# Preparation phase reordered: the layer-1 value projection goes ahead of the boundary-pick product, with new job numbers, a new home for the one-hot pick buffer, and the Vector engine's takes rearranged

A Trainium2 kernel in raw Bass, reviewed for correctness before it was run.

## The reference

~~~python
import numpy as np
import jax
import jax.numpy as jnp
def _softmax(x, axis=-1):
    return jax.nn.softmax(x, axis=axis)
def _gelu(x):
    return jax.nn.gelu(x, approximate=True)
def _silu(x):
    return jax.nn.silu(x)
def _sigmoid(x):
    return jax.nn.sigmoid(x)
def _layernorm(x, axis=-1, eps=1e-05):
    m = jnp.mean(x, axis=axis, keepdims=True)
    v = jnp.var(x, axis=axis, keepdims=True)
    return (x - m) / jnp.sqrt(v + eps)
def _scatter_add(tgt, idx, src, axis=0):
    return tgt.at[idx].add(src)
def _segment_sum(src, seg, n):
    return jax.ops.segment_sum(src, seg, n)
kernel_name = 'mk_xattn_seq_d2_seqx_r2_52002c'
def setup_inputs(seed: int=0):
    np.random.seed(seed)
    _w = jnp.asarray
    def _rec_inputs():
        import jax
        import jax.numpy as jnp
        _rk = jax.random.key(seed)
        x = -0.0005207 + 1.001 * jax.random.normal(jax.random.fold_in(_rk, 1), (2, 2048, 512), jnp.float32)
        _lenS = 2048 - jax.random.randint(jax.random.fold_in(_rk, 7), (2,), 0, max(1, 2048 // 4) + 1, jnp.int32)
        _lenS2 = 77 - jax.random.randint(jax.random.fold_in(_rk, 8), (2,), 0, max(1, 77 // 4) + 1, jnp.int32)
        _ctx_1024P = jax.random.normal(jax.random.fold_in(_rk, 11), (2, 16, 512), jnp.float32)
        _ctx_1024c = jax.random.dirichlet(jax.random.fold_in(_rk, 511), 0.3 * jnp.ones((16,), jnp.float32), (2, 77))
        _ctx_1024t = jnp.einsum('bsk,bkd->bsd', _ctx_1024c, _ctx_1024P)
        _ctx_1024t = _ctx_1024t * jax.lax.rsqrt(jnp.mean(jnp.square(_ctx_1024t)) + 1e-12) * 0.953939
        ctx_1024 = 4.13588e-05 + 0.999923 * (_ctx_1024t + 0.3 * jax.random.normal(jax.random.fold_in(_rk, 611), (2, 77, 512), jnp.float32))
        itok_S_0_4092 = jax.random.randint(jax.random.fold_in(_rk, 12), (2048,), 0, 4093, jnp.int32)
        return (x, ctx_1024, itok_S_0_4092)
    x, ctx_1024, itok_S_0_4092 = _rec_inputs()
    def _L0_xattn_setup():
        import jax, jax.numpy as jnp
        import numpy as np
        B, Q, K, D, H = (2, 512, 2048, 512, 16)
        DH = D // H
        LN_EPS = 1e-05
        def char_aware_mask(wb, cb, q_len, k_len):
            ws, we = (wb[:-1], wb[1:])
            nW = ws.shape[0]
            cs = cb[ws]
            ce = cb[we - 1]
            q = jnp.arange(q_len)
            i = jnp.clip(jnp.searchsorted(wb, q, side='right') - 1, 0, nW - 1)
            valid = (q >= ws[i]) & (q < we[i])
            j = jnp.arange(k_len)[None, :]
            in_char = (j >= cs[i][:, None]) & (j < ce[i][:, None])
            ps = ws[jnp.maximum(i - 1, 0)]
            in_prev = (i > 0)[:, None] & (j >= ps[:, None]) & (j < ws[i][:, None])
            ns = we[i]
            ne = wb[jnp.minimum(i + 2, nW)]
            in_next = (i < nW - 1)[:, None] & (j >= ns[:, None]) & (j < ne[:, None])
            return (valid[:, None] & (in_char | in_prev | in_next)).astype(jnp.float32)
        key = jax.random.key(seed)
        ks = jax.random.split(key, 10)
        queries = jax.random.normal(ks[0], (B, Q, D), jnp.float32)
        keys = jax.random.normal(ks[1], (B, K, D), jnp.float32)
        values = jax.random.normal(ks[2], (B, K, D), jnp.float32)
        word_boundaries = jnp.arange(0, Q + 1, 8, dtype=jnp.int32)
        char_boundaries = jnp.sort(jax.random.randint(ks[3], (Q,), 0, K + 1, dtype=jnp.int32))
        s = 0.02
        ln_gamma = jnp.ones((D,), jnp.float32)
        ln_beta = jnp.zeros((D,), jnp.float32)
        in_proj_w = jax.random.normal(ks[4], (3 * D, D), jnp.float32) * s
        in_proj_b = jnp.zeros((3 * D,), jnp.float32)
        out_w = jax.random.normal(ks[5], (D, D), jnp.float32) * s
        out_b = jnp.zeros((D,), jnp.float32)
        return dict(queries=queries, keys=keys, values=values, word_boundaries=word_boundaries, char_boundaries=char_boundaries, ln_gamma=ln_gamma, ln_beta=ln_beta, in_proj_w=in_proj_w, in_proj_b=in_proj_b, out_w=out_w, out_b=out_b)
    _L0_xattn_all = _L0_xattn_setup()
    _L0_xattn_in = {k: v for k, v in _L0_xattn_all.items() if k in ('word_boundaries', 'ln_gamma', 'ln_beta', 'in_proj_w', 'in_proj_b', 'out_w', 'out_b')}
    del _L0_xattn_all
    def _L1_xattn_setup():
        import jax, jax.numpy as jnp
        import numpy as np
        MODEL_DIM = 512
        NUM_HEADS = 8
        B, L = (16, 1024)
        key = jax.random.key(seed)
        ks = jax.random.split(key, 12)
        s = 1.0 / np.sqrt(MODEL_DIM)
        d = MODEL_DIM
        return {'query': jax.random.normal(ks[0], (B, L, d), jnp.float32), 'key_': jax.random.normal(ks[1], (B, L, d), jnp.float32), 'value': jax.random.normal(ks[2], (B, L, d), jnp.float32), 'Wq': jax.random.uniform(ks[3], (d, d), jnp.float32, -s, s), 'bq': jax.random.uniform(ks[4], (d,), jnp.float32, -s, s), 'Wk': jax.random.uniform(ks[5], (d, d), jnp.float32, -s, s), 'bk': jax.random.uniform(ks[6], (d,), jnp.float32, -s, s), 'Wv': jax.random.uniform(ks[7], (d, d), jnp.float32, -s, s), 'bv': jax.random.uniform(ks[8], (d,), jnp.float32, -s, s), 'Wo': jax.random.uniform(ks[9], (d, d), jnp.float32, -s, s), 'bo': jax.random.uniform(ks[10], (d,), jnp.float32, -s, s)}
    _L1_xattn_all = _L1_xattn_setup()
    _L1_xattn_in = {k: v for k, v in _L1_xattn_all.items() if k in ('Wq', 'bq', 'Wk', 'bk', 'Wv', 'bv', 'Wo', 'bo')}
    del _L1_xattn_all
    return {'x': x, 'ctx_1024': ctx_1024, 'itok_S_0_4092': itok_S_0_4092, 'L0_xattn_word_boundaries': _L0_xattn_in['word_boundaries'], 'L0_xattn_ln_gamma': _L0_xattn_in['ln_gamma'], 'L0_xattn_ln_beta': _L0_xattn_in['ln_beta'], 'L0_xattn_in_proj_w': _L0_xattn_in['in_proj_w'], 'L0_xattn_in_proj_b': _L0_xattn_in['in_proj_b'], 'L0_xattn_out_w': _L0_xattn_in['out_w'], 'L0_xattn_out_b': _L0_xattn_in['out_b'], 'L1_xattn_Wq': _L1_xattn_in['Wq'], 'L1_xattn_bq': _L1_xattn_in['bq'], 'L1_xattn_Wk': _L1_xattn_in['Wk'], 'L1_xattn_bk': _L1_xattn_in['bk'], 'L1_xattn_Wv': _L1_xattn_in['Wv'], 'L1_xattn_bv': _L1_xattn_in['bv'], 'L1_xattn_Wo': _L1_xattn_in['Wo'], 'L1_xattn_bo': _L1_xattn_in['bo']}
def reference(x, ctx_1024, itok_S_0_4092, L0_xattn_word_boundaries, L0_xattn_ln_gamma, L0_xattn_ln_beta, L0_xattn_in_proj_w, L0_xattn_in_proj_b, L0_xattn_out_w, L0_xattn_out_b, L1_xattn_Wq, L1_xattn_bq, L1_xattn_Wk, L1_xattn_bk, L1_xattn_Wv, L1_xattn_bv, L1_xattn_Wo, L1_xattn_bo):
    import jax
    import jax.numpy as jnp
    def _L0_xattn_ref(queries, keys, values, word_boundaries, char_boundaries, ln_gamma, ln_beta, in_proj_w, in_proj_b, out_w, out_b):
        import jax, jax.numpy as jnp
        import numpy as np
        B, Q, K, D, H = (2, 512, 2048, 512, 16)
        DH = D // H
        LN_EPS = 1e-05
        def char_aware_mask(wb, cb, q_len, k_len):
            ws, we = (wb[:-1], wb[1:])
            nW = ws.shape[0]
            cs = cb[ws]
            ce = cb[we - 1]
            q = jnp.arange(q_len)
            i = jnp.clip(jnp.searchsorted(wb, q, side='right') - 1, 0, nW - 1)
            valid = (q >= ws[i]) & (q < we[i])
            j = jnp.arange(k_len)[None, :]
            in_char = (j >= cs[i][:, None]) & (j < ce[i][:, None])
            ps = ws[jnp.maximum(i - 1, 0)]
            in_prev = (i > 0)[:, None] & (j >= ps[:, None]) & (j < ws[i][:, None])
            ns = we[i]
            ne = wb[jnp.minimum(i + 2, nW)]
            in_next = (i < nW - 1)[:, None] & (j >= ns[:, None]) & (j < ne[:, None])
            return (valid[:, None] & (in_char | in_prev | in_next)).astype(jnp.float32)
        b, q_len, d = queries.shape
        k_len = keys.shape[1]
        mask = char_aware_mask(word_boundaries, char_boundaries, q_len, k_len)
        mu = jnp.mean(queries, axis=-1, keepdims=True)
        var = jnp.var(queries, axis=-1, keepdims=True)
        x = (queries - mu) * jax.lax.rsqrt(var + LN_EPS) * ln_gamma + ln_beta
        wq, wk, wv = jnp.split(in_proj_w, 3, axis=0)
        bq, bk, bv = jnp.split(in_proj_b, 3)
        qh = (x @ wq.T + bq).reshape(b, q_len, H, DH)
        kh = (keys @ wk.T + bk).reshape(b, k_len, H, DH)
        vh = (values @ wv.T + bv).reshape(b, k_len, H, DH)
        scale = 1.0 / jnp.sqrt(jnp.asarray(DH, queries.dtype))
        scores = jnp.einsum('bqhd,bkhd->bhqk', qh * scale, kh) + mask[None, None]
        attn = jax.nn.softmax(scores, axis=-1)
        ctx = jnp.einsum('bhqk,bkhd->bqhd', attn, vh).reshape(b, q_len, d)
        out = ctx @ out_w.T + out_b
        return queries + out
    def _L1_xattn_ref(query, key_, value, Wq, bq, Wk, bk, Wv, bv, Wo, bo):
        import jax, jax.numpy as jnp
        import numpy as np
        MODEL_DIM = 512
        NUM_HEADS = 8
        B, L = (16, 1024)
        residual = query
        q = jnp.einsum('bld,de->ble', query, Wq) + bq
        k = jnp.einsum('bld,de->ble', key_, Wk) + bk
        v = jnp.einsum('bld,de->ble', value, Wv) + bv
        scale = (MODEL_DIM // NUM_HEADS) ** (-0.5)
        attn = jnp.einsum('bqd,bkd->bqk', q, k) * scale
        attn = jax.nn.softmax(attn, axis=-1)
        ctx = jnp.einsum('bqk,bkd->bqd', attn, v)
        out = jnp.einsum('bld,de->ble', ctx, Wo) + bo
        return residual + out
    x = _L0_xattn_ref(x, ctx_1024, ctx_1024, L0_xattn_word_boundaries, itok_S_0_4092, L0_xattn_ln_gamma, L0_xattn_ln_beta, L0_xattn_in_proj_w, L0_xattn_in_proj_b, L0_xattn_out_w, L0_xattn_out_b)
    x = _L1_xattn_ref(x, ctx_1024, ctx_1024, L1_xattn_Wq, L1_xattn_bq, L1_xattn_Wk, L1_xattn_bk, L1_xattn_Wv, L1_xattn_bv, L1_xattn_Wo, L1_xattn_bo)
    return x
_drawn_inputs = setup_inputs
def setup_inputs(seed=0):
    import zlib
    import numpy as np
    out = dict(_drawn_inputs(seed))
    spreads = {'L0_xattn_ln_gamma': (1.0, 0.6),
     'L0_xattn_ln_beta': (0.0, 0.8),
     'L0_xattn_in_proj_b': (0.0, 0.1),
     'L0_xattn_out_b': (0.0, 0.1)}
    factors = {'L1_xattn_bq': 8.0, 'L1_xattn_bk': 8.0, 'L1_xattn_bv': 4.008}
    for name, (base, spread) in spreads.items():
        noise = np.random.default_rng([zlib.crc32(name.encode()), seed]).standard_normal(out[name].shape)
        drawn = base * np.exp(spread * noise) if base else spread * noise
        out[name] = jnp.asarray(drawn.astype(out[name].dtype))
    for name, factor in factors.items():
        out[name] = (out[name] * factor).astype(out[name].dtype)
    return out
~~~

## The kernel before

This version passed the check below.

Parts that the change does not touch are left out, as marked.

~~~python
from contextlib import ExitStack
import concourse.bass as bass
from concourse import mybir
ALU = mybir.AluOpType
ACT = mybir.ActivationFunctionType
AX = mybir.AxisListType
F32 = mybir.dt.float32
F32R = mybir.dt.float32r
F16 = mybir.dt.float16
BF16 = mybir.dt.bfloat16
I32 = mybir.dt.int32
P = 128
EPS = 1e-5
def two_cross_attentions(
    nc: bass.Bass,
    x: bass.AP,
    ctx_in: bass.AP,
    char_bounds: bass.AP,
    word_bounds: bass.AP,
    gamma: bass.AP,
    beta: bass.AP,
    w_in: bass.AP,
# ... lines 23 to 34 left out
):
    B, S, D = x.shape
    J = ctx_in.shape[1]
    H = 16
    DH = D // H
    KT = D // P
    HPT = P // DH
    W = word_bounds.shape[0] - 1
    T = 512
    SUB = T // P
    QT = S // T
    NT = B * QT
    NCB = char_bounds.shape[0]
    CC = NCB // P
    SCALE0 = float(DH) ** -0.5
    SCALE1 = float(D // 8) ** -0.5
    GJ = HPT * J
    BJ = B * J
    NV = 9
    AHEAD = 2
    NPROB = HPT + AHEAD
    assert B == 2 and D == 512 and J <= 77 and W == 64 and CC == 16 and DH == 32
    x_t = x.rearrange("b (q s p) d -> b q p s d", s=SUB, p=P)
    out_t = out.rearrange("b (q s p) d -> b q p s d", s=SUB, p=P)
    with ExitStack() as ctx:
        def sem(name):
            return ctx.enter_context(nc.semaphore(name))
        def keep(name, shape, dt):
            return ctx.enter_context(nc.sbuf_tensor(name, shape, dt))
# ... lines 64 to 74 left out
        vw1_lo = keep("vw1_lo", [J + 2, B, D], F32R)
        m_hi = keep("m_hi", [P, KT, B, J], F32R)
        m_lo = keep("m_lo", [P, KT, B, J], F32R)
        w2_hi = keep("w2_hi", [P, KT, B, J], F32R)
        w2_lo = keep("w2_lo", [P, KT, B, J], F32R)
# ... lines 80 to 82 left out
        q_bias = keep("q_bias", [P, KT], F32)
        bv_cols = keep("bv_cols", [P, KT], F32)
        tok = keep("tok", [W, T], F16)
        wlo = keep("wlo", [W, 1], F32)
        whi = keep("whi", [W, 1], F32)
        banks = ctx.enter_context(nc.psum_tensor("banks", [P, 8, 512], F32))
        bank = [banks[:, i, :] for i in range(8)]
        xs = [keep(f"x{i}", [P, SUB, D], F32) for i in range(2)]
        att = keep("att", [P, 2, T], F32)
        stats = keep("stats", [P, SUB, 6], F32)
        mean = [keep(f"mean{i}", [P, SUB], F32) for i in range(2)]
        mdiff = keep("mdiff", [P, SUB], F32)
        veps = keep("veps", [P, SUB], F32)
        mhalf = keep("mhalf", [P, SUB], F32)
        rstd = keep("rstd", [P, SUB], F32)
        std = [keep(f"std{i}", [P, SUB], F32) for i in range(2)]
        with ExitStack() as prep:
            def tmp(name, shape, dt):
                return prep.enter_context(nc.sbuf_tensor(name, shape, dt))
            ones = tmp("ones", [P, P], F32)
            vcols = tmp("vcols", [P, NV * KT], F32)
            w_in_sb = tmp("w_in_sb", [P, 3 * KT, D], F32)
            wo1_sb = w_in_sb[:, 0:KT, :]
            wk1_sb = w_in_sb[:, KT:2 * KT, :]
            w_out_sb = tmp("w_out_sb", [P, KT, D], F32)
            wq1_sb = tmp("wq1_sb", [P, KT, D], F32)
            wv1_sb = tmp("wv1_sb", [P, KT, D], F32)
            wT1 = tmp("wT1", [P, KT, D], F32)
            vw1 = wT1[0:J + 2, 0:B, :]
            ctx_sb = tmp("ctx_sb", [J, B, D], F32)
            bq1_cols = tmp("bq1_cols", [P, KT], F32)
            kT = tmp("kT", [P, KT, B, J], F32)
            kT_hi = tmp("kT_hi", [P, KT, B, J], F32R)
            kT_lo = tmp("kT_lo", [P, KT, B, J], F32R)
            vwT = kT[:, :, :, :].rearrange("p k b j -> p k (b j)")
            k1T = tmp("k1T", [P, KT, BJ], F32)
            m_f = tmp("m_f", [P, KT, B, J], F32)
            with ExitStack() as early:
                pick = early.enter_context(nc.sbuf_tensor("pick", [P, CC, 2 * W], BF16))
            v1T = tmp("v1T", [P, KT, BJ], F32)
            w2_f = tmp("w2_f", [P, KT, B, J], F32)
            vrows = tmp("vrows", [NV * KT, P], F32)
            gs = tmp("gs", [P, KT], F32)
            cb_i = tmp("cb_i", [CC, P], I32)
            cb_f = tmp("cb_f", [CC, P], F32)
            cb_c = tmp("cb_c", [P, CC], BF16)
            wb_i = tmp("wb_i", [P, W + 1], I32)
            wb32 = tmp("wb32", [P, W + 1], F32)
            widx = tmp("widx", [P, 2 * W], F32)
            widx2 = tmp("widx2", [P, 2 * W], F32)
            kcol = tmp("kcol", [P, CC], F32)
            wcol_i = tmp("wcol_i", [W, 4], I32)
            wcol = tmp("wcol", [W, 4], F32)
            ce_cs = tmp("ce_cs", [P, 1], F32)
            act_mark = tmp("act_mark", [P, 1], F32)
            beta_rows = tmp("beta_rows", [P, D], F32)
            p1ones = tmp("p1ones", [P, 2], F32)
            dve_mark = tmp("dve_mark", [P, 1], F32)
            cend = tmp("cend", [W, 1], F32)
            ge = tmp("ge", [W, 3, J], F32)
            rng = tmp("rng", [W, 3, J], F32)
            wT0 = tmp("wT0", [P, KT, D], F32)
            ctxT0 = tmp("ctxT0", [P, KT, BJ], F32)
            v0T = tmp("v0T", [P, KT, BJ], F32)
        with ExitStack() as last_only:
            rd_last = last_only.enter_context(nc.sbuf_tensor("rd_last", [P, 2, T], F32))
        zT_hi = keep("zT_hi", [P, KT, T], F32R)
        zT_lo = keep("zT_lo", [P, KT, T], F32R)
# ... lines 151 to 154 left out
        with ExitStack() as heads_only:
            prob = heads_only.enter_context(nc.sbuf_tensor("prob", [J, NPROB, T], F32))
# ... lines 157 to 165 left out
        with ExitStack() as z_only:
            z = z_only.enter_context(nc.sbuf_tensor("z", [P, SUB, D], F32))
# ... lines 168 to 183 left out
        s_wv = sem("s_wv")
        s_w1 = [sem(f"s_w1_{i}") for i in range(5)]
        s_bias1 = sem("s_bias1")
        s_kstack = sem("s_kstack")
# ... lines 188 to 193 left out
        gs_ready = sem("gs_ready")
        hi_done = sem("hi_done")
        wo_split = sem("wo_split")
        prep_lo = sem("prep_lo")
        qb_step = sem("qb_step")
        qb_step2 = sem("qb_step2")
# ... lines 200 to 233 left out
        rd_ready = sem("rd_ready")
        onehot_ready = sem("onehot_ready")
        scores_done = sem("scores_done")
        prob_ready = sem("prob_ready")
        group_used = sem("group_used")
        att_ready = sem("att_ready")
        atthi_ready = sem("atthi_ready")
        attlo_ready = sem("attlo_ready")
        s1a_done = sem("s1a_done")
        s1a_ready = sem("s1a_ready")
        s1_turned = sem("s1_turned")
        nmax1_ready = sem("nmax1_ready")
        e1_ready = sem("e1_ready")
        p1_ready = sem("p1_ready")
        p1_turned = sem("p1_turned")
        p1Thi_ready = sem("p1Thi_ready")
        p1Tlo_ready = sem("p1Tlo_ready")
        out_done = sem("out_done")
        out_ready = sem("out_ready")
        def at(t, per, c):
            return t * per + c
        JCTX = 0
        JWK = JCTX + 2
        JV = JWK + KT
        JK = JV + 1
        JWQ = JK + KT
        JWQ1 = JWQ + KT
        JK1 = JWQ1 + KT
        JM = JK1 + KT
        JP = JM + KT
        JV1 = JP + 1
        JWO = JV1 + KT
        JVWT = JWO + KT
        JVW = JVWT + KT
        JW2 = JVW + B
        JCOL = JW2 + KT
        JC = JCOL + 1
        JWV = JC + 1
        NJ = JWV + KT
        assert JV % 2 == 0
        ACT_JOBS = (NJ + 1) // 2
        NCONST = 8 + KT + 2 * B
        SCORE_BANKS = [(0, 1, 7)[h % 3] for h in range(H - HPT)] + [0, 1] * (HPT // 2)
        TURN_BANKS = (7, 7, 0, 1)
        MAX_BANKS = (2, 7, 0, 1)
        V_BQ, V_BK, V_GAMMA, V_BETA, V_BOUT, V_BQ1, V_BK1, V_BV1, V_BV = range(NV)
        def taken(eng, n):
            if n % 2 == 0:
                eng.wait_ge(act_took, n // 2 + 1)
            else:
                eng.wait_ge(dve_took, n // 2 + 1)
        def vcol(v, k):
            return vcols[:, v * KT + k:v * KT + k + 1]
        block = ctx.enter_context(nc.Block())
        @block.sync
        def _(sp):
            w_in_v = w_in.rearrange("(t p) d -> p t d", p=P)
            def rows(dst, src, signal):
                sp.dma_start(dst[:, :, :], src.rearrange("(t p) d -> p t d", p=P)).then_inc(signal, 16)
            sp.dma_start(ctx_sb[:, :, :], ctx_in.rearrange("b j d -> j b d")).then_inc(s_ctx, 16)
            sp.dma_start(w_in_sb[:, KT:2 * KT, :], w_in_v[:, KT:2 * KT, :]).then_inc(s_wk, 16)
            vecs = [b_in[0:D], b_in[D:2 * D], gamma, beta, b_out, bq1, bk1, bv1, b_in[2 * D:3 * D]]
# ... lines 296 to 299 left out
            sp.dma_start(beta_rows[:, :], beta.rearrange("(o d) -> o d", o=1).broadcast_to([P, D])).then_inc(s_wq, 16)
            rows(wq1_sb, wq1, s_w1[0])
            wb = word_bounds.rearrange("(w o) -> w o", o=1)
            with nc.allow_non_contiguous_dma(reason="65 word boundaries, one per partition"):
                for dst, src in (((0, W, 0), (0, W)), ((0, W, 1), (1, W + 1)),
                                 ((0, 1, 2), (0, 1)), ((1, W, 2), (0, W - 1)),
# ... lines 306 to 308 left out
            sp.wait_ge(job_done, JWK + KT)
            rows(wk1_sb, wk1, s_w1[1])
            for sub in range(SUB):
                sp.dma_start(xs[0][:, sub, :], x_t[0, 0, :, sub]).then_inc(x_loaded[0][sub], 16)
            rows(wv1_sb, wv1, s_w1[2])
            rows(w_out_sb, w_out, s_w1[3])
            sp.wait_ge(job_done, JWQ + KT)
            sp.wait_ge(qb_step, KT)
            rows(wo1_sb, wo1, s_w1[4])
            sp.dma_start(w_in_sb[:, 2 * KT:3 * KT, :], w_in_v[:, 2 * KT:3 * KT, :]).then_inc(s_wv, 16)
            sp.wait_ge(k_split, 1)
            for slot, src in enumerate((kT_hi, kT_hi, kT_lo)):
                for a in range(HPT):
                    for b in range(B):
                        sp.dma_start(kstack[DH * slot:DH * (slot + 1), b, a::HPT, :].bitcast(F32),
                                     src[DH * a:DH * (a + 1), :, b, :].bitcast(F32)).then_inc(s_kstack, 16)
            sp.wait_ge(job_done, JM + KT)
            for b in range(B):
                sp.dma_start(vw1[J:J + 1, b, :], bo1.rearrange("(o d) -> o d", o=1)).then_inc(s_bias1, 16)
# ... lines 328 to 355 left out
            def tile(t, q, s, more=True, loads=True):
# ... lines 357 to 360 left out
                if loads:
                    load(t, q + 1, s)
            with sp.Fori(0, QT - 1) as i:
                for s in range(2):
                    tile(2 * i + s, i, s)
# ... lines 366 to 370 left out
        def _(pool):
# ... lines 372 to 389 left out
            ready(pool.iota(tok[:, :], pattern=[[1, T]], base=0, channel_multiplier=0,
                      allow_small_or_imprecise_dtypes=True))
            ready(pool.iota(kcol[:, :], pattern=[[P, CC]], base=0, channel_multiplier=1,
                      allow_small_or_imprecise_dtypes=True))
            pool.memset(mhalf[:, :], -0.5).then_inc(pads_ready, 1)
# ... lines 395 to 413 left out
            pool.wait_ge(pads_ready, 2)
            with pool.Fori(0, NT - 1) as t:
                root(t + 1)
                for g in range(KT - 1):
                    pool.wait_ge(atthi_ready, at(t, KT, g + 1))
                    pool.tensor_tensor(attT_lo[:, g, :], att[:, g % 2, :], attT_hi[:, g, :],
                                       ALU.subtract).then_inc(attlo_ready, 1)
        @block.tensor
        def _(pe):
# ... lines 423 to 426 left out
            def turn_weight(n0, src, row0, k):
# ... lines 428 to 430 left out
                last.then_inc(job_done, 1)
            def product(n, terms, shape):
                b = job(n)
                for i, (l, r) in enumerate(terms):
                    last = pe.matmul(b[0:shape[0], 0:shape[1]], l, r, start=i == 0, stop=i == len(terms) - 1)
                last.then_inc(job_done, 1)
            def mf(k):
                return m_f[:, k, :, :].rearrange("p b j -> p (b j)")
            pe.wait_ge(const_ready, 1)
            pe.wait_ge(s_ctx, 16)
            for n in range(2):
                b = job(JCTX + n)
                for kk in range(2):
                    for bb in range(B):
                        k = 2 * n + kk
                        last = pe.transpose(b[:, kk * BJ + bb * J:kk * BJ + (bb + 1) * J],
                                            ctx_sb[:, bb, k * P:(k + 1) * P], ident[0:J, 0:J])
                last.then_inc(job_done, 1)
            pe.wait_ge(s_wk, 16)
            for k in range(KT):
                turn_weight(JWK, w_in_sb, KT, k)
            pe.wait_ge(s_vec, 16 * (NV + 1))
            b = job(JV)
            pe.wait_ge(cb_ready, 1)
            pe.transpose(b[:, 0:NV * KT], vrows[:, :], ident[0:NV * KT, 0:NV * KT])
            pe.transpose(b[:, NV * KT:NV * KT + CC], cb_f[:, :], ident[0:CC, 0:CC]).then_inc(job_done, 1)
            for n in (JWK + 3, JWK + 2, JCTX, JCTX + 1):
                taken(pe, n)
            for m in range(KT):
                product(JK + m, [(wT1[:, k, m * P:(m + 1) * P], ctxT0[:, k, :]) for k in range(KT)], (P, BJ))
            pe.wait_ge(s_wq, 32)
            for k in range(KT):
                turn_weight(JWQ, w_in_sb, 0, k)
            pe.wait_ge(s_w1[0], 16)
            for k in range(KT):
                turn_weight(JWQ1, wq1_sb, 0, k)
            pe.wait_ge(s_w1[1], 16)
            for m in range(KT):
                product(JK1 + m, [(wk1_sb[:, k, m * P:(m + 1) * P], ctxT0[:, k, :]) for k in range(KT)], (P, BJ))
            taken(pe, JV)
            taken(pe, JK1 + 3)
            taken(pe, JK1 + 2)
            for m in range(KT):
                product(JM + m, [(wT1[:, k, m * P:(m + 1) * P], k1T[:, k, :]) for k in range(KT)], (P, BJ))
            pe.wait_ge(pick_ready, CC)
            b = job(JP)
            for c in range(CC):
                last = pe.matmul(b[:, 0:1], pick[:, c, :], cb_c[:, c:c + 1], start=c == 0, stop=c == CC - 1)
            last.then_inc(job_done, 1)
            pe.wait_ge(s_w1[2], 16)
            for m in range(KT):
                product(JV1 + m, [(wv1_sb[:, k, m * P:(m + 1) * P], ctxT0[:, k, :]) for k in range(KT)], (P, BJ))
            pe.wait_ge(s_w1[3], 16)
            for k in range(KT):
                turn_weight(JWO, w_out_sb, 0, k)
            taken(pe, JV1 + 3)
            taken(pe, JV1 + 2)
            pe.wait_ge(s_w1[4], 16)
            for m in range(KT):
                product(JVWT + m, [(wo1_sb[:, k, m * P:(m + 1) * P], v1T[:, k, :]) for k in range(KT)], (P, BJ))
            for m in range(KT):
                taken(pe, JVWT + m)
            for bb in range(B):
                b = job(JVW + bb)
                for k in range(KT):
                    last = pe.transpose(b[0:J, k * P:(k + 1) * P], vwT[:, k, bb * J:(bb + 1) * J], ident[:, :])
                last.then_inc(job_done, 1)
            taken(pe, JM + 3)
            taken(pe, JM + 2)
            for m in range(KT):
                product(JW2 + m, [(w_out_sb[:, k, m * P:(m + 1) * P], mf(k)) for k in range(KT)], (P, BJ))
            pe.wait_ge(const_ready, 2)
            product(JCOL, [(ones[:, :], mf(k)) for k in range(KT)], (P, BJ))
            pe.wait_ge(bq1_ready, 1)
            b = job(JC)
            for bb in range(B):
                for k in range(KT):
                    pe.matmul(b[0:J, bb:bb + 1], m_f[:, k, bb, :], vcol(V_BOUT, k), start=k == 0, stop=False)
                for k in range(KT):
                    last = pe.matmul(b[0:J, bb:bb + 1], k1T[:, k, bb * J:(bb + 1) * J], bq1_cols[:, k:k + 1],
                                     start=False, stop=k == KT - 1)
# ... lines 512 to 536 left out
            kd = (kdiag_hi, kdiag_lo)
            mm = (m_hi, m_lo)
            w2 = (w2_hi, w2_lo)
            def project_q(t, s, t_prev=None):
# ... lines 541 to 644 left out
            def v0_transposed(m):
                for k in range(KT):
                    last = pe.matmul(bank[3 + m][:, 0:BJ], wT0[:, k, m * P:(m + 1) * P], ctxT0[:, k, :],
                                     start=k == 0, stop=k == KT - 1)
                last.then_inc(v0T_done, 1)
# ... lines 650 to 674 left out
            def tile(t, q, s, more=True):
# ... lines 676 to 724 left out
                second_out(t, s, 3)
            with pe.Fori(0, QT - 1) as i:
                for s in range(2):
                    tile(2 * i + s, i, s)
            tile(NT - 2, QT - 1, 0)
            tile(NT - 1, QT - 1, 1, more=False)
        def takes(n):
            b = bank[n % 8]
            for j0, dst in ((JWQ, wT0), (JWK, wT1), (JWV, wT0), (JWO, wT0), (JWQ1, wT1)):
                if j0 <= n < j0 + KT:
                    return dst[:, n - j0, :], b[:, :], None, None
            if JCTX <= n < JCTX + 2:
                k = 2 * (n - JCTX)
                return ctxT0[:, k:k + 2, :].rearrange("p k j -> p (k j)"), b[:, 0:2 * BJ], None, None
            if JVW <= n < JVW + B:
                return vw1[0:J, n - JVW, :], b[0:J, :], None, None
            for j0, dst, v, f in ((JK, kT, V_BK, None), (JK1, k1T, V_BK1, None), (JV1, v1T, V_BV1, None),
                                  (JM, m_f, None, SCALE1), (JW2, w2_f, None, None), (JVWT, vwT, None, None)):
                if j0 <= n < j0 + KT:
                    d = dst[:, n - j0]
                    if len(d.shape) == 3:
                        d = d.rearrange("p b j -> p (b j)")
                    return d, b[:, 0:BJ], None if v is None else vcol(v, n - j0), f
            if n == JCOL:
                return colm[:, :, :].rearrange("p b j -> p (b j)"), b[:, 0:BJ], None, None
            if n == JC:
                return c_col[:, :], b[0:J, 0:B], None, None
            if n == JP:
                return ce_cs[:, :], b[:, 0:1], None, None
        @block.scalar
        def _(act):
            def take(n):
                act.wait_ge(job_done, n + 1)
                if n == JV:
                    b = bank[JV % 8]
                    act.activation(cb_c[:, :], b[:, NV * KT:NV * KT + CC], ACT.Copy).then_inc(cb_ready, 1)
                    act.activation(vcols[:, :], b[:, 0:NV * KT], ACT.Copy).then_inc(act_took, 1)
                    return
                dst, src, bias, factor = takes(n)
                if bias is not None:
                    taken(act, JV)
                    act.activation(dst, src, ACT.Identity, bias=bias).then_inc(act_took, 1)
                else:
                    act.activation(dst, src, ACT.Copy, scale=1.0 if factor is None else factor)\
                       .then_inc(act_took, 1)
            def take_all(j0, j1):
                for n in range(j0 + j0 % 2, j1, 2):
                    take(n)
            take_all(JCTX, JWQ)
            for n in range(JK, JK + KT):
                taken(act, n)
            act.activation(kT_hi[:, :, :, :], kT[:, :, :, :], ACT.Copy).then_inc(hi_done, 1)
            take_all(JWQ, JWQ1)
            act.wait_ge(gs_ready, 1)
            for k in range(KT):
                taken(act, JWQ + k)
                act.activation(wqT_hi[:, k, :], wT0[:, k, :], ACT.Copy, scale=gs[:, k:k + 1]).then_inc(hi_done, 1)
            take_all(JWQ1, JK1)
            act.wait_ge(const_ready, 4)
            act.wait_ge(hi_done, 1)
            for b in range(B):
                for a in range(HPT):
                    rows = slice(DH * a, DH * (a + 1))
                    act.activation(kdiag_hi[rows, b, :, a * J:(a + 1) * J], kT_hi[rows, :, b, :], ACT.Copy)\
                       .then_inc(kdiag_done, 1)
            take_all(JK1, JP)
            for n in range(JM, JM + KT):
                taken(act, n)
            act.activation(m_hi[:, :, :, :], m_f[:, :, :, :], ACT.Copy).then_inc(hi_done, 1)
            take_all(JP, JWO)
            act.wait_ge(wq_split, KT)
            take_all(JWO, JVWT)
            act.wait_ge(k_split, 1)
            take_all(JVWT, JVW)
            for k in range(KT):
                taken(act, JWO + k)
                act.activation(woT_hi[:, k, :], wT0[:, k, :], ACT.Copy).then_inc(hi_done, 1)
            take_all(JVW, JW2)
            taken(act, JVW)
            taken(act, JVW + 1)
            act.wait_ge(s_bias1, 16 * 2 * B)
            act.activation(vw1_hi[:, :, :], vw1, ACT.Copy).then_inc(hi_done, 1)
            take_all(JW2, JCOL)
            for n in range(JW2, JW2 + KT):
                taken(act, n)
            act.activation(w2_hi[:, :, :, :], w2_f[:, :, :, :], ACT.Copy).then_inc(hi_done, 1)
            take_all(JCOL, JWV)
            act.wait_ge(wo_split, KT)
            take_all(JWV, NJ)
            act.wait_ge(act_took, ACT_JOBS)
            act.wait_ge(hi_done, 2 * KT + 4)
            act.activation(act_mark[:, :], vcols[:, 0:1], ACT.Copy).then_inc(act_prepared, 1)
            def z_high(t, sub):
                act.wait_ge(z_turned, at(t, SUB, sub + 1))
                act.activation(zT_hi[:, :, sub * P:(sub + 1) * P],
                               bank[TURN_BANKS[sub]][:, :].rearrange("p (k c) -> p k c", k=KT), ACT.Copy).then_inc(zhi_ready, 1)
            def q_high(t, s, before=None):
                for m in range(KT):
                    if before is not None and m >= 2:
# ... lines 824 to 841 left out
            for m in range(0, KT, 2):
                act.wait_ge(v0T_done, m + 1)
                act.activation(v0T[:, m, :], bank[3 + m][:, 0:BJ], ACT.Identity, bias=bv_cols[:, m:m + 1])\
                   .then_inc(v0T_ready, 1)
            act.wait_ge(v0_done, 1)
            act.activation(v0[:, 0, :], bank[3][0:J, :], ACT.Copy).then_inc(v0_ready, 1)
            def tile(t, s, more=True):
# ... lines 849 to 875 left out
                act.activation(p1T_hi[:, :], bank[7][0:J + 2, :], ACT.Copy).then_inc(p1Thi_ready, 1)
            with act.Fori(0, QT - 1) as i:
                for s in range(2):
                    tile(2 * i + s, s)
# ... lines 880 to 882 left out
        def _(dve):
# ... lines 884 to 910 left out
            def normalise(t, q, s):
# ... lines 912 to 918 left out
                count(dve.tensor_tensor(mean[s][:, :], even[:, :, 1], odd[:, :, 1], ALU.add))
                count(dve.tensor_tensor(mdiff[:, :], even[:, :, 1], odd[:, :, 1], ALU.subtract))
                own(dve.tensor_tensor(veps[:, :], even[:, :, 2], odd[:, :, 2], ALU.add))
                count(dve.tensor_scalar(mean[s][:, :], mean[s][:, :], 0.5, None, ALU.mult))
# ... lines 923 to 928 left out
            def z_part(t, s, sub, dst=None):
                dve.tensor_scalar(z[:, sub, :] if dst is None else dst, xs[s][:, sub, :], mean[s][:, sub:sub + 1], rstd[:, sub:sub + 1],
                                  ALU.subtract, ALU.mult).then_inc(z_ready, 1)
            def z_low(t, sub):
                dve.wait_ge(zhi_ready, at(t, SUB, sub + 1))
                part = slice(sub * P, (sub + 1) * P)
                dve.tensor_tensor(zT_lo[:, :, part], bank[TURN_BANKS[sub]][:, :].rearrange("p (k c) -> p k c", k=KT),
                                  zT_hi[:, :, part], ALU.subtract).then_inc(zlo_ready, 1)
            def q_low(t, m):
                dve.wait_ge(qhi_ready, at(t, KT, m + 1))
                dve.scalar_tensor_tensor(out=q_lo[:, m, :], in0=bank[m % 3][:, :], scalar=q_bias[:, m:m + 1],
                                         in1=q_hi[:, m, :], op0=ALU.add, op1=ALU.subtract).then_inc(qlo_ready, 1)
            def take_max(t, us=range(SUB * KT)):
                for u in us:
# ... lines 943 to 947 left out
            def split_max(t):
                dve.wait_ge(max_taken, at(t, SUB * KT, SUB * KT))
                own(dve.tensor_copy(mx_hr, mx))
                own(dve.tensor_copy(mx2[:, :, 0:H], mx_hr))
                dve.tensor_tensor(mx2[:, :, H:2 * H], mx, mx_hr, ALU.subtract).then_inc(mx_ready, 1)
            def one_hot():
                own(dve.tensor_scalar(begun[:, :], tok[:, :], wlo[:, :], None, ALU.is_ge))
# ... lines 955 to 973 left out
            def att_low(t, g):
                dve.wait_ge(atthi_ready, at(t, KT, g + 1))
                dve.tensor_tensor(attT_lo[:, g, :], att[:, g % 2, :], attT_hi[:, g, :],
                                  ALU.subtract).then_inc(attlo_ready, 1)
            def take_all(j0, j1):
                for n in range(j0 + 1 - j0 % 2, j1, 2):
                    take(n)
            def pick_chunks(c0, c1):
                for c in range(c0, c1):
                    dve.tensor_scalar(pick[:, c, :], widx[:, :], kcol[:, c:c + 1], None, ALU.is_equal)\
                       .then_inc(pick_ready, 1)
            take_all(JCTX, JV)
            dve.wait_ge(s_vec, 16 * (NV + 1))
            dve.tensor_scalar(cb_f[:, :], cb_i[:, :], 0, J, ALU.max, ALU.min).then_inc(cb_ready, 1)
            taken(dve, JV)
            dve.tensor_copy(bv_cols[:, :], vcols[:, V_BV * KT:(V_BV + 1) * KT]).then_inc(prep_lo, 1)
            dve.tensor_scalar(gs[:, :], vcols[:, V_GAMMA * KT:(V_GAMMA + 1) * KT], SCALE0, None,
                              ALU.mult).then_inc(gs_ready, 1)
            dve.wait_ge(s_wq, 32)
            for m in range(KT):
                dve.tensor_tensor(att[:, m % 2, :], w_in_sb[:, m, :], beta_rows[:, :], ALU.mult).then_inc(qb_step, 1)
                if m % 2:
                    take(JK + m - JK % 2)
                    dve.wait_ge(qb_step, m + 1)
                    dve.tensor_reduce(q_bias[:, m - 1:m + 1], att[:, :, :], AX.X, ALU.add).then_inc(qb_step2, 1)
                    dve.wait_ge(qb_step2, m // 2 + 1)
            link(dve.tensor_tensor(q_bias[:, :], q_bias[:, :], vcols[:, V_BQ * KT:(V_BQ + 1) * KT], ALU.add))
            link(dve.tensor_scalar(q_bias[:, :], q_bias[:, :], SCALE0, None, ALU.mult))
            dve.wait_ge(hi_done, 1)
            dve.tensor_tensor(kT_lo[:, :, :, :], kT[:, :, :, :], kT_hi[:, :, :, :], ALU.subtract).then_inc(k_split, 1)
            take_all(JWQ, JWQ1)
            dve.wait_ge(gs_ready, 1)
            for k in range(KT):
                dve.wait_ge(hi_done, 2 + k)
                dve.scalar_tensor_tensor(out=wqT_lo[:, k, :], in0=wT0[:, k, :], scalar=gs[:, k:k + 1],
                                         in1=wqT_hi[:, k, :], op0=ALU.mult, op1=ALU.subtract).then_inc(wq_split, 1)
            dve.wait_ge(const_ready, 6)
            dve.wait_ge(s_word, 16 * 7)
            link(dve.tensor_copy(wb32[:, :], wb_i[:, :]))
            dve.tensor_copy(widx[:, 0:W], wb32[:, 0:W])
            link(dve.tensor_scalar(widx[:, W:2 * W], wb32[:, 1:W + 1], 1.0, None, ALU.subtract))
            link(dve.tensor_scalar(widx2[:, :], widx[:, :], 0.0, float(NCB), ALU.is_lt, ALU.mult))
            link(dve.tensor_tensor(widx2[:, :], widx2[:, :], widx[:, :], ALU.add))
            link(dve.tensor_scalar(widx[:, :], widx2[:, :], 0.0, float(NCB - 1), ALU.max, ALU.min))
            take_all(JWQ1, JK1)
            take_all(JK1, JM)
            pick_chunks(0, CC)
            dve.tensor_scalar(bq1_cols[:, :], vcols[:, V_BQ1 * KT:(V_BQ1 + 1) * KT], SCALE1, None, ALU.mult)\
               .then_inc(bq1_ready, 1)
            normalise(0, 0, 0)
            z_part(0, 0, 0, att[:, 0, :])
            z_part(0, 0, 1, att[:, 1, :])
            take_all(JM, JP)
            dve.wait_ge(hi_done, KT + 2)
            dve.tensor_tensor(m_lo[:, :, :, :], m_f[:, :, :, :], m_hi[:, :, :, :], ALU.subtract).then_inc(prep_lo, 1)
            dve.wait_ge(const_ready, 4)
            dve.wait_ge(k_split, 1)
            for b in range(B):
                for a in range(HPT):
                    rows = slice(DH * a, DH * (a + 1))
                    dve.tensor_copy(kdiag_lo[rows, b, :, a * J:(a + 1) * J], kT_lo[rows, :, b, :])\
                       .then_inc(kdiag_done, 1)
            take_all(JP, JWO)
            take_all(JWO, JVW)
            for k in range(KT):
                dve.wait_ge(hi_done, KT + 3 + k)
                dve.tensor_tensor(woT_lo[:, k, :], wT0[:, k, :], woT_hi[:, k, :], ALU.subtract).then_inc(wo_split, 1)
            take_all(JVW, JW2)
            link(dve.tensor_copy(wcol[:, :], wcol_i[:, :]))
            taken(dve, JP)
            link(dve.tensor_copy(cend[:, :], ce_cs[W:2 * W, :]))
            link(dve.tensor_copy(wlo[:, :], wcol[:, 0:1]))
            link(dve.tensor_copy(whi[:, :], wcol[:, 1:2]))
            bounds = ((ce_cs[0:W, :], cend[:, :]), (wcol[:, 2:3], wcol[:, 0:1]), (wcol[:, 1:2], wcol[:, 3:4]))
            for r, (lo, hi) in enumerate(bounds):
                link(dve.tensor_scalar(ge[:, r, :], tok[:, 0:J], lo, None, ALU.is_ge))
                link(dve.scalar_tensor_tensor(out=rng[:, r, :], in0=tok[:, 0:J], scalar=hi, in1=ge[:, r, :],
                                              op0=ALU.is_lt, op1=ALU.mult))
            link(dve.tensor_tensor(rng[:, 0, :], rng[:, 0, :], rng[:, 1, :], ALU.max))
            link(dve.tensor_tensor(rng[:, 0, :], rng[:, 0, :], rng[:, 2, :], ALU.max))
            dve.tensor_copy(maskw[0:W, :], rng[:, 0, :]).then_inc(prep_lo, 1)
            dve.wait_ge(hi_done, 2 * KT + 3)
            dve.tensor_tensor(vw1_lo[:, :, :], vw1, vw1_hi[:, :, :], ALU.subtract).then_inc(prep_lo, 1)
            take_all(JW2, JCOL)
            dve.wait_ge(hi_done, 2 * KT + 4)
            dve.tensor_tensor(w2_lo[:, :, :, :], w2_f[:, :, :, :], w2_hi[:, :, :, :], ALU.subtract).then_inc(prep_lo, 1)
            take_all(JCOL, NJ)
            dve.wait_ge(prep_lo, 5)
            dve.wait_ge(kdiag_done, 2 * B * HPT)
            dve.wait_ge(wo_split, KT)
            dve.wait_ge(dve_took, NJ - ACT_JOBS)
            dve.memset(p1ones[:, :], 1.0).then_inc(out_ready, SUB)
# ... lines 1066 to 1080 left out
            for m in range(1, KT, 2):
                dve.wait_ge(v0T_done, m + 1)
                dve.tensor_scalar(v0T[:, m, :], bank[3 + m][:, 0:BJ], bv_cols[:, m:m + 1], None, ALU.add)\
                   .then_inc(v0T_ready, 1)
            dve.wait_ge(v0_done, 2)
# ... lines 1086 to 1088 left out
            NSTEP = 2 * (SUB + 6 + 1 + 2 * SUB + 1 + SUB + 2 + KT) + 3
            def tile(t, q, s, more=True):
# ... lines 1091 to 1110 left out
                if more:
# ... lines 1112 to 1116 left out
                    if s == 1:
                        own(dve.tensor_scalar(wlo[:, :], wlo[:, :], float(T), None, ALU.subtract))
                        own(dve.tensor_scalar(whi[:, :], whi[:, :], float(T), None, ALU.subtract))
                        one_hot()
                own_all([dve.tensor_scalar(sc1b[:, sub, :], colm[:, s, :], mean[s][:, sub:sub + 1], None, ALU.mult)
# ... lines 1122 to 1137 left out
                dve.wait_ge(p1Thi_ready, at(t, 1, 1))
                dve.tensor_tensor(p1T_lo[:, :], bank[7][0:J + 2, :], p1T_hi[:, :], ALU.subtract)\
                   .then_inc(p1Tlo_ready, 1)
                for sub in range(SUB):
                    dve.wait_ge(out_done, at(t, SUB, sub + 1))
                    dve.tensor_tensor(xs[s][:, sub, :], bank[3 + sub][:, :], xs[s][:, sub, :],
                                      ALU.add).then_inc(out_ready, 1)
            with dve.Fori(0, QT - 1) as i:
                base[0] = i * NSTEP + first
                cnt[0] = 0
# ... lines 1148 to 1154 left out
_INS = ["x", "ctx_1024", "itok_S_0_4092", "L0_xattn_word_boundaries", "L0_xattn_ln_gamma", "L0_xattn_ln_beta",
# ... lines 1156 to 1158 left out
def kernel(**inputs):
    import numpy as _np
    import concourse.bacc as _bacc
    from concourse import mybir as _mybir
    from concourse.bass_utils import run_bass_kernel_spmd as _run
    nc = _bacc.Bacc("TRN2", target_bir_lowering=False, num_devices=1)
    arrays, args = {}, []
    for name in _INS:
        a = _np.ascontiguousarray(inputs[name])
        arrays[f"in_{name}_dram"] = a
        args.append(nc.dram_tensor(f"in_{name}_dram", a.shape, _mybir.dt.from_np(a.dtype), kind="ExternalInput").ap())
    shape = tuple(inputs["x"].shape)
    args.append(nc.dram_tensor("out_0_dram", shape, _mybir.dt.float32, kind="ExternalOutput").ap())
# ... lines 1172 to 1175 left out
~~~

## The change

The change keeps the tensor engine supplied during preparation. The four layer-1 value products need only `wv1_sb` and `ctxT0`, so they now run before the product that waits for the sixteen `pick` chunks. `pick` leaves the space of `v1T`, which is now written earlier, and takes the space of `ctx_sb`, which is finished once the context is transposed. The Vector engine empties the `JWQ1`, `JK1`, `JM` and `JV1` banks earlier and does the first tile's normalisation afterwards.

~~~diff
--- before.py
+++ after.py
@@ -108,18 +108,18 @@
             wq1_sb = tmp("wq1_sb", [P, KT, D], F32)
             wv1_sb = tmp("wv1_sb", [P, KT, D], F32)
             wT1 = tmp("wT1", [P, KT, D], F32)
             vw1 = wT1[0:J + 2, 0:B, :]
-            ctx_sb = tmp("ctx_sb", [J, B, D], F32)
+            with ExitStack() as early:
+                ctx_sb = early.enter_context(nc.sbuf_tensor("ctx_sb", [J, B, D], F32))
+            pick = tmp("pick", [P, CC, 2 * W], BF16)
             bq1_cols = tmp("bq1_cols", [P, KT], F32)
             kT = tmp("kT", [P, KT, B, J], F32)
             kT_hi = tmp("kT_hi", [P, KT, B, J], F32R)
             kT_lo = tmp("kT_lo", [P, KT, B, J], F32R)
             vwT = kT[:, :, :, :].rearrange("p k b j -> p k (b j)")
             k1T = tmp("k1T", [P, KT, BJ], F32)
             m_f = tmp("m_f", [P, KT, B, J], F32)
-            with ExitStack() as early:
-                pick = early.enter_context(nc.sbuf_tensor("pick", [P, CC, 2 * W], BF16))
             v1T = tmp("v1T", [P, KT, BJ], F32)
             w2_f = tmp("w2_f", [P, KT, B, J], F32)
             vrows = tmp("vrows", [NV * KT, P], F32)
             gs = tmp("gs", [P, KT], F32)
@@ -259,11 +259,11 @@
         JWQ = JK + KT
         JWQ1 = JWQ + KT
         JK1 = JWQ1 + KT
         JM = JK1 + KT
-        JP = JM + KT
-        JV1 = JP + 1
-        JWO = JV1 + KT
+        JV1 = JM + KT
+        JP = JV1 + KT
+        JWO = JP + 1
         JVWT = JWO + KT
         JVW = JVWT + KT
         JW2 = JVW + B
         JCOL = JW2 + KT
@@ -471,16 +471,16 @@
             taken(pe, JK1 + 3)
             taken(pe, JK1 + 2)
             for m in range(KT):
                 product(JM + m, [(wT1[:, k, m * P:(m + 1) * P], k1T[:, k, :]) for k in range(KT)], (P, BJ))
+            pe.wait_ge(s_w1[2], 16)
+            for m in range(KT):
+                product(JV1 + m, [(wv1_sb[:, k, m * P:(m + 1) * P], ctxT0[:, k, :]) for k in range(KT)], (P, BJ))
             pe.wait_ge(pick_ready, CC)
             b = job(JP)
             for c in range(CC):
                 last = pe.matmul(b[:, 0:1], pick[:, c, :], cb_c[:, c:c + 1], start=c == 0, stop=c == CC - 1)
             last.then_inc(job_done, 1)
-            pe.wait_ge(s_w1[2], 16)
-            for m in range(KT):
-                product(JV1 + m, [(wv1_sb[:, k, m * P:(m + 1) * P], ctxT0[:, k, :]) for k in range(KT)], (P, BJ))
             pe.wait_ge(s_w1[3], 16)
             for k in range(KT):
                 turn_weight(JWO, w_out_sb, 0, k)
             taken(pe, JV1 + 3)
@@ -786,13 +786,13 @@
                 for a in range(HPT):
                     rows = slice(DH * a, DH * (a + 1))
                     act.activation(kdiag_hi[rows, b, :, a * J:(a + 1) * J], kT_hi[rows, :, b, :], ACT.Copy)\
                        .then_inc(kdiag_done, 1)
-            take_all(JK1, JP)
+            take_all(JK1, JV1)
             for n in range(JM, JM + KT):
                 taken(act, n)
             act.activation(m_hi[:, :, :, :], m_f[:, :, :, :], ACT.Copy).then_inc(hi_done, 1)
-            take_all(JP, JWO)
+            take_all(JV1, JWO)
             act.wait_ge(wq_split, KT)
             take_all(JWO, JVWT)
             act.wait_ge(k_split, 1)
             take_all(JVWT, JVW)
@@ -1001,8 +1001,9 @@
             link(dve.tensor_scalar(q_bias[:, :], q_bias[:, :], SCALE0, None, ALU.mult))
             dve.wait_ge(hi_done, 1)
             dve.tensor_tensor(kT_lo[:, :, :, :], kT[:, :, :, :], kT_hi[:, :, :, :], ALU.subtract).then_inc(k_split, 1)
             take_all(JWQ, JWQ1)
+            take_all(JWQ1, JM)
             dve.wait_ge(gs_ready, 1)
             for k in range(KT):
                 dve.wait_ge(hi_done, 2 + k)
                 dve.scalar_tensor_tensor(out=wqT_lo[:, k, :], in0=wT0[:, k, :], scalar=gs[:, k:k + 1],
@@ -1014,27 +1015,25 @@
             link(dve.tensor_scalar(widx[:, W:2 * W], wb32[:, 1:W + 1], 1.0, None, ALU.subtract))
             link(dve.tensor_scalar(widx2[:, :], widx[:, :], 0.0, float(NCB), ALU.is_lt, ALU.mult))
             link(dve.tensor_tensor(widx2[:, :], widx2[:, :], widx[:, :], ALU.add))
             link(dve.tensor_scalar(widx[:, :], widx2[:, :], 0.0, float(NCB - 1), ALU.max, ALU.min))
-            take_all(JWQ1, JK1)
-            take_all(JK1, JM)
             pick_chunks(0, CC)
             dve.tensor_scalar(bq1_cols[:, :], vcols[:, V_BQ1 * KT:(V_BQ1 + 1) * KT], SCALE1, None, ALU.mult)\
                .then_inc(bq1_ready, 1)
+            take_all(JM, JV1)
+            dve.wait_ge(hi_done, KT + 2)
+            dve.tensor_tensor(m_lo[:, :, :, :], m_f[:, :, :, :], m_hi[:, :, :, :], ALU.subtract).then_inc(prep_lo, 1)
+            take_all(JV1, JWO)
             normalise(0, 0, 0)
             z_part(0, 0, 0, att[:, 0, :])
             z_part(0, 0, 1, att[:, 1, :])
-            take_all(JM, JP)
-            dve.wait_ge(hi_done, KT + 2)
-            dve.tensor_tensor(m_lo[:, :, :, :], m_f[:, :, :, :], m_hi[:, :, :, :], ALU.subtract).then_inc(prep_lo, 1)
             dve.wait_ge(const_ready, 4)
             dve.wait_ge(k_split, 1)
             for b in range(B):
                 for a in range(HPT):
                     rows = slice(DH * a, DH * (a + 1))
                     dve.tensor_copy(kdiag_lo[rows, b, :, a * J:(a + 1) * J], kT_lo[rows, :, b, :])\
                        .then_inc(kdiag_done, 1)
-            take_all(JP, JWO)
             take_all(JWO, JVW)
             for k in range(KT):
                 dve.wait_ge(hi_done, KT + 3 + k)
                 dve.tensor_tensor(woT_lo[:, k, :], wT0[:, k, :], woT_hi[:, k, :], ALU.subtract).then_inc(wo_split, 1)
~~~

## The check

The check is the build for the chip, then a run in the instruction-level simulator with its race detector on. The run must end, and the outputs must be finite and agree with the reference within bounds. The ways it can end:

A. it passes
B. a data race: two accesses to the same memory (SBUF, PSUM or DRAM) that nothing orders, a PSUM bank conflict among them
C. a semaphore race: a wait that different increments can meet, or an increment or clear that is not ordered with a wait and can change what the wait sees
D. deadlock or hang: instructions wait on each other for ever, whether the build finds the cycle, the simulator stops, or the run times out
E. NaN or inf turns up in an output or on the way
F. wrong values: finite, but they differ from the reference by more than the check allows
G. a read of memory that was never written or still holds another tile's data, or an access out of bounds
H. the build refuses the kernel: no space, an operand or instruction that the hardware rules do not allow, or a check of the builder such as low-precision accumulation
I. the chip stops the program with an error

## The review, before the run

**Memory of `pick` over `ctx_sb` (the riskiest part).** `ctx_sb` is [77, 2, 512] fp32, 4096 bytes per partition. `pick` is [128, 16, 128] bf16, also 4096 bytes. The `early` stack closes at once, so `pick` takes the same bytes and every later temporary keeps its address. The footprint does not grow.
- During preparation, the writers of those bytes are the context DMA and then `pick_chunks` on the Vector engine. The visible readers of `ctx_sb` are the transposes of jobs 0 and 1.
- PE starts them after `pe.wait_ge(s_ctx, 16)`, and each job ends with `last.then_inc(job_done, 1)`.
- The Vector engine's `take_all(JCTX, JV)` begins with job 1, which needs `job_done >= 2`. By `pick_chunks` it has also taken job 21. Both the DMA write and the PE reads are therefore ordered before the overwrite.
- `pick` is read in JP after `pe.wait_ge(pick_ready, CC)`, and 16 chunks give 16 increments.
- `v1T` and `w2_f` no longer share bytes with `pick`, so running JV1 before JP is safe.

**Job numbers.** JWQ=11, JWQ1=15, JK1=19, JM=23, JV1=27..30, JP=31, JWO=32, NJ=52. JP was 27 and is now 31. Both are odd, so the Vector engine still takes it. Jobs from JWO onward and `ACT_JOBS`=26 are unchanged.

**Takes must ascend, because `taken` counts `n // 2 + 1`.**
- Vector: 1, 3, 5, 7, 9, 11, 13, then `take_all(JWQ1, JM)` gives 15, 17, 19, 21, then 23, 25, then 27, 29, 31, then 33 and on. None is skipped or repeated.
- Scalar: `take_all(JK1, JV1)` gives 20, 22, 24, 26 and `take_all(JV1, JWO)` gives 28, 30. These are the same job numbers as before.
- In `takes`, 27..30 match the `JV1` row and 31 falls through to `n == JP`.

**Value operand.** PE waits `taken(pe, JV1 + 3)`, now Scalar job 30, and `taken(pe, JV1 + 2)`, now Vector job 29. With in-order takes these cover 27..30, all of `v1T`.

**PSUM.** The body of `job` is not shown. If it waits for job n-8, as eight rotating banks imply, JV1 uses banks 3..6 after takes 19..22. JP uses bank 7 after take 23, which the Vector engine makes before it waits for JP.

**Deadlock.** The Vector engine now waits for jobs 15..21 before `wqT_lo`.
- Those jobs need takes 7..13, the `wq1` and `wk1` loads, and `ctxT0`. The Scalar takes among them come before any wait on `wq_split`.
- Scalar's `wqT_hi` needs `gs_ready` and jobs 11..14, all issued earlier.
- Vector takes 23 and 25 precede its wait `hi_done >= KT + 2`, and Scalar raises that after jobs 23..26. JP waits for chunks made before take 23.
- `normalise` now follows take 31, but no PE or Scalar job up to 31 needs its result.

**Reuse of operands.**
- `wT1`: take 15 needs `job_done >= 16`, after the JK products that read the old contents.
- `vw1` rows: the bias DMA still waits for `job_done >= JM + KT`, which is 27, so the JM products are finished with `wT1`.
- `m_lo`: `hi_done` reaches 6 at `m_hi`, as before.
- `att`: the reduces into `q_bias` are waited for through `qb_step2` before `z_part` overwrites it.

**Completion counts.** `prep_lo` still reaches 5, `kdiag_done` 16 and `hi_done` 12. The relative order of the `link` and `own` chains is unchanged.

**Numerics.** The same products are formed from the same operands. No new buffer is read before it is written.

**Least trust:** the lifetime of `ctx_sb`, since an omitted late reader would see `pick` data. The later value work shown reads `ctxT0`, not `ctx_sb`.

A 91%, B 3%, C 1%, D 2%, E 0.5%, F 1%, G 0.5%, H 0.5%, I 0.5%

Forecast: A.

## The result

The version passed the check.

## An earlier try

An earlier version of this change failed with a data race:

~~~text
RaceCondition: Single-core race (core 0)
READ(pick) without proper synchronization with prior op WRITE(v1T) which is DVE instruction #54, but this READ is only synchronized with DVE instructions through #51.
Prior Instruction I-3010 : DVE TensorScalarPtr wait:S[job_done]>=28 out=[dt.float32@v1T_set:[[616, 128], [1, 154]]] in=[dt.float32@banks_set+1536:[[4096, 128], [1, 154]], dt.float32@vcols_set+28:[[36, 128], [1, 1]]] op0=AluOpType.add reverse0=False op1=AluOpType.bypass reverse1=False apply_transpose=False is_tensor_scalar_addr=False is_scalar_tensor_tensor=False is_tensor_tensor_scan=False negate_second_output=False  update:S[dve_took]++1
Current Instruction I-616 :  PE Matmult wait:S[dve_took]>=12 out=[dt.float32@banks_set+3584:[[4096, 128], [1, 1]]] in=[dt.bfloat16@cb_c_set:[[16, 128], [1, 1]], dt.bfloat16@pick_set:[[2048, 128], [1, 128]]] start_tensor_calc=True stop_tensor_calc=False tile_size=(128, 128) tile_position=(0, 0) 
~~~

From that version to this one:

~~~diff
--- before.py
+++ after.py
@@ -103,28 +103,28 @@
             vcols = tmp("vcols", [P, NV * KT], F32)
             w_in_sb = tmp("w_in_sb", [P, 3 * KT, D], F32)
             wo1_sb = w_in_sb[:, 0:KT, :]
             wk1_sb = w_in_sb[:, KT:2 * KT, :]
             w_out_sb = tmp("w_out_sb", [P, KT, D], F32)
             wq1_sb = tmp("wq1_sb", [P, KT, D], F32)
             wv1_sb = tmp("wv1_sb", [P, KT, D], F32)
             wT1 = tmp("wT1", [P, KT, D], F32)
             vw1 = wT1[0:J + 2, 0:B, :]
-            ctx_sb = tmp("ctx_sb", [J, B, D], F32)
+            with ExitStack() as early:
+                ctx_sb = early.enter_context(nc.sbuf_tensor("ctx_sb", [J, B, D], F32))
+            pick = tmp("pick", [P, CC, 2 * W], BF16)
             bq1_cols = tmp("bq1_cols", [P, KT], F32)
             kT = tmp("kT", [P, KT, B, J], F32)
             kT_hi = tmp("kT_hi", [P, KT, B, J], F32R)
             kT_lo = tmp("kT_lo", [P, KT, B, J], F32R)
             vwT = kT[:, :, :, :].rearrange("p k b j -> p k (b j)")
             k1T = tmp("k1T", [P, KT, BJ], F32)
             m_f = tmp("m_f", [P, KT, B, J], F32)
-            with ExitStack() as early:
-                pick = early.enter_context(nc.sbuf_tensor("pick", [P, CC, 2 * W], BF16))
             v1T = tmp("v1T", [P, KT, BJ], F32)
             w2_f = tmp("w2_f", [P, KT, B, J], F32)
             vrows = tmp("vrows", [NV * KT, P], F32)
             gs = tmp("gs", [P, KT], F32)
             cb_i = tmp("cb_i", [CC, P], I32)
             cb_f = tmp("cb_f", [CC, P], F32)
             cb_c = tmp("cb_c", [P, CC], BF16)
             wb_i = tmp("wb_i", [P, W + 1], I32)
             wb32 = tmp("wb32", [P, W + 1], F32)
~~~

## Which parts matter

Each of these was run through the same check:

- the change without its part at lines 263 to 475 (from `JP = JM + KT`) of the kernel before: deadlocked ("DeadlockException: Deadlock detected! / simulate(): machine quiescent with 21 timeline(s) still parked — deadlock: /   core 0 I-121: parked on SemWait { wait: SyncWait { sync_type: semaphore, id: 159, ant_name: Some("qlo_ready"), wait_mode: sem_ge_imm, wait_value: Some(2), wait_reg: None }, receive_overhead_ns: 0 }")
- the change without its part at lines 1018 to 1023 (from `take_all(JWQ1, JK1)`) of the kernel before: failed with a data race ("PsumBankConflict: PSUM bank conflict (core 0): DVE READ(banks) and the earlier PE WRITE(banks) both use PSUM bank 7, partitions 0-31, and nothing orders them: the earlier instruction is PE instruction #94 and engine DVE is only synchronized with PE instructions through #86. Two engines may not access one 2048-byte PSUM bank within the same 32-partition quadrant at the same time, reads included and whether or not their bytes overlap (here partitions 0-127 on PE and 0-127 on DVE): the bank is one single-ported RAM per partition and the hardware does not ar")
- the change without its part at lines 1026 to 1036 (from `take_all(JM, JP)`) of the kernel before: failed with a data race ("PsumBankConflict: PSUM bank conflict (core 0): DVE READ(banks) and the earlier PE WRITE(banks) both use PSUM bank 7, partitions 0-31, and nothing orders them: the earlier instruction is PE instruction #170 and engine DVE is only synchronized with PE instructions through #138. Two engines may not access one 2048-byte PSUM bank within the same 32-partition quadrant at the same time, reads included and whether or not their bytes overlap (here partitions 0-127 on PE and 0-127 on DVE): the bank is one single-ported RAM per partition and the hardware does not ")

## Why

**Where `pick` lives decides the result.** The earlier try differs from the passing version only in the placement of `pick` and `ctx_sb`. There `pick` still lay in the `early` stack that closed just before `v1T`, so the two shared bytes. The race detector stopped it on `READ(pick)` against `WRITE(v1T)`.

The numbers in that message fit the code. The write waits for `job_done` of at least 28, so it is the Vector engine's take of job 27, the first `JV1` product. The read writes `banks_set+3584`, which is bank 7, where job 31 (JP) belongs. PE reached it after only `dve_took` of at least 12, the count that take 23 gives.

Take 27 comes after take 23 on the Vector engine, so PE's wait does not cover that write; and take 27 waits only for job 27, not for JP, so nothing kept JP's reads of `pick` ahead of it. Its 616 bytes cover chunks 0 and 1 and part of chunk 2, at 256 bytes a chunk. Wrong values would be possible as well, but the run stopped at the race.

**What the new home rests on.** `ctx_sb` and `pick` are both 4096 bytes per partition, and `early` now closes directly before `pick = tmp(...)`.
- PE reads `ctx_sb` in jobs 0 and 1 after `pe.wait_ge(s_ctx, 16)`, and each job ends with `last.then_inc(job_done, 1)`.
- The Vector engine takes job 1 at `take_all(JCTX, JV)`, long before `pick_chunks(0, CC)`. The context load and the transposes are therefore ordered before the overwrite.
- JP waits for `pe.wait_ge(pick_ready, CC)`, and 16 chunks give 16 increments.

**Bank reuse.** The wait in the earlier try's message shows that JP waits for the take eight jobs back: 31 - 8 = 23, and 23 // 2 + 1 = 12. The scheme needs each job taken once and in rising order. On the Vector engine the new order is 15, 17, 19, 21, then 23, 25, then 27, 29, 31.

Two runs break this.
- With lines 1018 to 1023 left out, the old takes of 15 to 21 stay beside the new ones and takes 23 to 31 disappear. The conflict is in bank 7, which jobs 15 and 23 share.
- With lines 1026 to 1036 left out, takes 23 to 31 appear twice. Bank 7 conflicts again, and jobs 23, 31 and 39 share it.

If each `turn_weight` is four PE instructions (its body is left out), the printed PE numbers fit. In the first run #86 ends job 21 and #94 ends job 23. In the second #138 ends JP and #170 ends job 39.

**The deadlocked run.** By its line range it undoes the new job numbers and the inserted `JV1` products, while the deletion at the old place remains. PE then never issues those four products, so `job_done` runs four short.

In PE's order the `JVWT` products come first and `taken(pe, JVWT + m)` follows. After them 36 jobs are done. At that `taken`, PE waits for the Scalar engine's take of job 36. The Scalar engine, at `take_all(JVWT, JVW)`, waits for `job_done` of at least 37. This is worked out from counts. The message, as printed, names only one of 21 parked waits, on `qlo_ready`, which lies downstream.

**Not settled.** No run keeps the new product order, issues and takes each job once, and places the takes differently among the Vector engine's other work. Whether taking 23 to 31 ahead of `normalise` is needed for correctness is not run. Keeping `pick` over `v1T` and adding a wait for JP before the `v1T` takes is also not run.

## On a chip

No chip run is shown, so the outcome on hardware and any time saved by keeping PE busy are open. The Trainium skill's page on PSUM says that a bank collision on a chip raises an error and can return wrong data; the simulator's bank check passed here, but its agreement with the chip on this kernel is not shown.

## The review in hindsight

The forecast was right. The deciding step was the pair of lifetimes: "`v1T` and `w2_f` no longer share bytes with `pick`, so running JV1 before JP is safe", together with the proof that `ctx_sb` is finished before `pick_chunks`. The earlier try shows that the first half is exactly what separates a race from a pass.

Listing the takes, 15 through 31 with none skipped or repeated, was the other useful step. The two bank-7 conflicts fit takes that are repeated. The review's condition "If it waits for job n-8" is confirmed for JP by the `dve_took` of at least 12 in the earlier try's message.

The review gave the old sharing one line and did not work out what it would have done. Take 27 against JP's read would have shown how the move of `pick` and the move of `JV1` depend on each other. This is a gap in explanation, not an error. The remaining arguments on deadlock and on `wT1` and `att` agree with the pass.

## What to carry to other kernels

When a producer is moved earlier, list every buffer that shares bytes with its result and check that their last reads are ordered before the new write; the earlier try raced because `v1T` was written before `pick` was known to be read. When jobs rotate over PSUM banks and are counted by takes, write out the take sequence of each engine after the edit: each job must be issued once and taken once, in rising order. The runs above show a bank conflict in both versions that repeated takes, one of which also left others out, and a deadlock in the run that, by its line range, no longer issued four of the jobs.
